# A change to a kernel

A Trainium2 kernel in raw Bass. Each change is traced through the code before it is run; then its result is given, and at the end why.

## The inputs

From the reference program:

~~~python
kernel_name = 'mk_vit_tower_cls_d2_tok_img256_r4_4430fb'
~~~

The reference program's inputs, by name, type and shape:

~~~text
x: float32 [32, 1, 224, 224]
cls_tok: float32 [1, 1, 64]
L0_tok_W: float32 [64, 49]
L0_tok_b: float32 [64]
L0_tok_pos: float32 [1, 1024, 64]
L0_attn_wq: float32 [64, 64]
L0_attn_wk: float32 [64, 64]
L0_attn_wv: float32 [64, 64]
L0_attn_wa: float32 [64, 128]
L0_attn_wg: float32 [64, 64]
L0_attn_wo: float32 [64, 64]
L0_attn_gn_weight: float32 [64]
L0_attn_gn_bias: float32 [64]
L0_attn_bias: float32 [64]
L0_ffn_attention_mask: float32 [8, 1, 1, 1024]
L0_ffn_wr: float32 [64, 1]
L0_ffn_br: float32 [1]
L0_ffn_w1: float32 [64, 256]
L0_ffn_b1: float32 [256]
L0_ffn_w2: float32 [256, 64]
L0_ffn_b2: float32 [64]
L1_attn_W_ih: float32 [64, 64]
L1_attn_W_hh: float32 [64, 64]
L1_attn_b_ih: float32 [64]
L1_attn_b_hh: float32 [64]
L1_ffn_ln1_w: float32 [64]
L1_ffn_ln2_w: float32 [64]
L1_ffn_wq: float32 [64, 64]
L1_ffn_wk: float32 [32, 64]
L1_ffn_wv: float32 [32, 64]
L1_ffn_wo: float32 [64, 64]
L1_ffn_router_w: float32 [8, 64]
L1_ffn_w1: float32 [8, 170, 64]
L1_ffn_w2: float32 [8, 64, 170]
L1_ffn_w3: float32 [8, 170, 64]
~~~

## The kernel

This version passes the check below. Parts that the changes do not touch are left out, as marked.

~~~python
import numpy as np
import concourse.bass as bass
from concourse import mybir
from contextlib import ExitStack
F32 = mybir.dt.float32
BF16 = mybir.dt.bfloat16
ALU = mybir.AluOpType
ACT = mybir.ActivationFunctionType
AX = mybir.AxisListType
B = 32
D = 64
T = 1025
CH = 257
HP = 2 * CH
TP = 2 * HP
PD = 49
KSEL = 511
NH, NKV, HD = 4, 2, 16
TB, NTB = 114, 9
SB, NSB = 128, 8
TC, NTC = 342, 3
TQ = TC * NTC
NE, HID = 8, 170
NTL = -(-NE * HID // 128)
RB = 103
# ... lines 26 to 29 left out
NT = len(TERMS)
class Place:
# ... lines 32 to 35 left out
    def sb(self, ctx, name, shape, dt=F32):
        return ctx.enter_context(self.nc.sbuf_tensor(name, shape, dt))
    def ps(self, ctx, name, shape, dt=F32):
        return ctx.enter_context(self.nc.psum_tensor(name, shape, dt))
    def sem(self, name):
        self.used.append(self.sems.enter_context(self.nc.semaphore(name)))
        return self.used[-1]
# ... lines 43 to 46 left out
            def _(sp):
                for s in used:
                    sp.sem_clear(s)
# ... lines 50 to 53 left out
def mm2(nc, out, lhsT, rhs, start=True, stop=True):
    for c in range(2):
        last = nc.tensor.matmul(out[:, c, 0:CH], lhsT, rhs[:, c, :], start=start, stop=stop)
    return last
# ... lines 58 to 70 left out
        def _(sp):
            for dst, src in dmas:
                sp.dma_start(dst, src).then_inc(ready, 16)
            sp.wait_ge(ready, 16 * len(dmas))
def embed_phase(nc, P, A, H):
    with ExitStack() as c:
# ... lines 77 to 86 left out
        with nc.Block() as block:
            @block.sync
            def _(sp):
                with sp.Fori(0, B // 2) as j:
                    for k in range(2):
                        i = 2 * j + k
                        sp.wait_ge(patch_free, i + 1)
                        sp.dma_start(patch[k][:], patches[:, i, :, :]).then_inc(patch_ready[k], 16)
            @block.tensor
            def _(pe):
                pe.sem_inc(patch_free, 2)
                with pe.Fori(0, B // 2) as j:
                    for k in range(2):
                        i = 2 * j + k
                        pe.wait_ge(patch_ready[k], 16 * j + 16)
                        pe.wait_ge(emb_free, i + 1)
                        last = mm2(nc, emb[k], wtok[:], patch[k])
                        last.then_inc(emb_ready, 1)
                        pe.wait_ge(emb_ready, i + 1)
                        pe.sem_inc(patch_free, 1)
            @block.vector
            def _(dve):
                nc.vector.tensor_scalar(pos[0:64, 1:HP], pos[0:64, 1:HP], tokb[0:64, 0:1], None, ALU.add)
                nc.vector.tensor_scalar(pos[64:128, :], pos[64:128, :], tokb[64:128, 0:1], None,
                                        ALU.add).then_inc(posb_ready, 1)
                dve.wait_ge(posb_ready, 1)
                dve.sem_inc(emb_free, 2)
                pos2 = pos[:].rearrange("p (c n) -> p c n", c=2)
                with dve.Fori(0, B // 2) as j:
                    for k in range(2):
                        i = 2 * j + k
                        dve.wait_ge(emb_ready, i + 1)
                        nc.vector.tensor_tensor(H[:, i, :, :], emb[k][:, :, 0:CH], pos2,
                                                ALU.add).then_inc(emb_free, 1)
def norm_phase(nc, P, name, cst, src, dst, eps, centre, spill=None):
    with ExitStack() as c:
        sq = [P.sb(c, f"{name}_sq{k}", [128, 2, CH]) for k in range(2)]
        lg = [P.sb(c, f"{name}_lg{k}", [128, 2, CH]) for k in range(2)]
        rs = [P.sb(c, f"{name}_rs{k}", [128, 2, CH]) for k in range(2)]
        cen = [P.ps(c, f"{name}_cen{k}", [128, 2, 512]) for k in range(2)]
# ... lines 127 to 182 stand in the diff
        gnb, ab = P.sb(c, "gate_gnb", [128, 1]), P.sb(c, "gate_ab", [128, 1])
        sl = [P.sb(c, f"gate_sl{k}", [128, 2, CH]) for k in range(2)]
        g = [P.ps(c, f"gate_g{k}", [128, 2, 512]) for k in range(2)]
        y = [P.ps(c, f"gate_y{k}", [128, 2, 512]) for k in range(2)]
        load_phase(nc, P, [(wg[:], A["wg"]), (wo[:], A["wo"]), (gnb[:], A["gnb"]), (ab[:], A["attn_b"])], "gate")
        wo_scaled, g_ready, silu_ready = (P.sem(f"gate_{x}") for x in ("wo_scaled", "g_ready", "silu_ready"))
        y_ready, y_added = P.sem("gate_y_ready"), P.sem("gate_y_added")
        with nc.Block() as block:
            @block.tensor
            def _(pe):
                pe.wait_ge(wo_scaled, 1)
                with pe.Fori(0, B // 2) as j:
                    for k in range(2):
                        i = 2 * j + k
                        pe.wait_ge(y_added, i + 1)
                        mm2(nc, g[k], wg[:], XN[:, i, :, :]).then_inc(g_ready, 1)
                    for k in range(2):
                        i = 2 * j + k
                        pe.wait_ge(silu_ready, i + 1)
                        mm2(nc, y[k], wo[:], sl[k]).then_inc(y_ready, 1)
            @block.scalar
            def _(act):
                act.preload_act_table_set("silu_and_others")
                with act.Fori(0, B // 2) as j:
                    for k in range(2):
                        i = 2 * j + k
                        act.wait_ge(g_ready, i + 1)
                        nc.scalar.activation(sl[k][:], g[k][:, :, 0:CH], ACT.Silu).then_inc(silu_ready, 1)
            @block.vector
            def _(dve):
                nc.vector.tensor_scalar(wo[:], wo[:], gnb[:, 0:1], None, ALU.mult).then_inc(wo_scaled, 1)
                dve.sem_inc(y_added, 2)
                with dve.Fori(0, B // 2) as j:
                    for k in range(2):
                        i = 2 * j + k
                        dve.wait_ge(y_ready, i + 1)
                        nc.vector.scalar_tensor_tensor(H[:, i, :, :], y[k][:, :, 0:CH], ab[:, 0:1], H[:, i, :, :],
                                                       ALU.add, ALU.add).then_inc(y_added, 1)
def token_weight_phase(nc, P, A, XN, wr_rows):
    with ExitStack() as c:
# ... lines 223 to 227 left out
        stored = [P.sem(f"wr_stored{k}") for k in range(2)]
        with nc.Block() as block:
            @block.tensor
            def _(pe):
                with pe.Fori(0, B // 2) as j:
                    for k in range(2):
                        i = 2 * j + k
                        pe.wait_ge(w_copied, i + 1)
                        mm2(nc, w[k], wr[:], XN[:, i, :, :]).then_inc(w_ready, 1)
            @block.scalar
            def _(act):
                act.sem_inc(w_copied, 2)
                for k in range(2):
                    act.sem_inc(stored[k], 32)
                with act.Fori(0, B // 2) as j:
                    for k in range(2):
                        i = 2 * j + k
                        act.wait_ge(w_ready, i + 1)
                        act.wait_ge(stored[k], 32 * j + 32)
                        nc.scalar.activation(row[k][:], w[k][:, :, 0:CH], ACT.Identity,
                                             bias=br[:, 0:1]).then_inc(w_copied, 1)
# ... lines 249 to 260 left out
def top_phase(nc, P, wr_rows, sel_rows):
    with ExitStack() as c:
        w = P.sb(c, "top_w", [B, TP])
        left = P.sb(c, "top_left", [B, T + 1])
        most = P.sb(c, "top_most", [B, 8])
        loaded, step, stored = P.sem("top_loaded"), P.sem("top_step"), P.sem("top_stored")
# ... lines 267 to 269 left out
            def _(sp):
                sp.dma_start(w[:], wr_rows.rearrange("b h n -> b (h n)")).then_inc(loaded, 16)
                sp.wait_ge(step, 2 + 128 + 3)
                sp.dma_start(sel_rows.rearrange("b h n -> b (h n)"), w[:]).then_inc(stored, 16)
                sp.wait_ge(stored, 16)
# ... lines 275 to 289 left out
def mlp_phase(nc, P, A, H, XN, sel_rows):
    with ExitStack() as c:
# ... lines 292 to 302 left out
        with nc.Block() as block:
            @block.sync
            def _(sp):
                with sp.Fori(0, B // 2) as j:
                    for k in range(2):
                        i = 2 * j + k
                        sp.wait_ge(y_read, i + 1)
                        for h in range(2):
                            sp.dma_start(sel[k][64 * h:64 * h + 64, :, :].rearrange("p c n -> p (c n)"),
                                         sel_rows[bass.ds(i, 1), h, :].broadcast_to([64, HP]))\
                                .then_inc(sel_ready[k], 16)
# ... lines 314 to 329 left out
            def _(act):
                act.preload_act_table_set("gelu_apprx_tanh_and_others")
                act.sem_inc(gelu_ready, 2)
                with act.Fori(0, B // 2) as j:
                    for k in range(2):
                        i = 2 * j + k
                        for m in range(4):
                            act.wait_ge(u_ready, 4 * i + m + 1)
                            nc.scalar.activation(act_out[k][:, m, :, :], u[m % 2][:, :, 0:CH], ACT.Gelu_apprx_tanh,
                                                 bias=b1[:, m:m + 1]).then_inc(gelu_ready, 1)
            @block.gpsimd
            def _(pool):
                with pool.Fori(0, B // 2) as j:
                    for k in range(2):
                        i = 2 * j + k
                        nc.gpsimd.tensor_tensor(H[:, i, :, :], H[:, i, :, :], XN[:, i, :, :], op=ALU.add)\
                            .then_inc(r_ready, 1)
# ... lines 347 to 364 left out
def rnn_phase(nc, P, A, H, XN):
    with ExitStack() as c:
# ... lines 367 to 373 left out
        with nc.Block() as block:
            @block.tensor
            def _(pe):
                with pe.Fori(0, B // 2) as j:
                    for k in range(2):
                        i = 2 * j + k
                        for q in range(2):
                            nc.tensor.matmul(z[k][:, q, 0:CH], wih[:], XN[:, i, q, :], start=True, stop=False)
                        for q in range(2):
                            pe.wait_ge(tanh_done[q], i + 1)
                            nc.tensor.matmul(z[k][:, q, 0:CH], whh[:], hid[1 - k][:, q, :], start=False, stop=True)\
                                .then_inc(z_ready[q], 1)
# ... lines 386 to 398 left out
            def _(dve):
# ... lines 400 to 403 left out
                with dve.Fori(0, B // 2) as j:
                    for k in range(2):
# ... lines 406 to 408 left out
                        nc.vector.tensor_tensor(H[:, i, :, :], H[:, i, :, :], hid[k][:], ALU.add).then_inc(added, 1)
def qkv_phase(nc, P, A, HN, cst, parts_d, va_d):
    NQK = (NH + NKV) * HD
    with ExitStack() as c:
        wq = P.sb(c, "wqkv", [128, 2, 2, 128])
        ln1 = P.sb(c, "ln1", [128, 1])
        cos, sin = P.sb(c, "cos", [NQK, TP]), P.sb(c, "sin", [NQK, TP])
        qc = [P.sb(c, f"qc{k}", [NQK, TP]) for k in range(2)]
        qs = [P.sb(c, f"qs{k}", [NQK, TP]) for k in range(2)]
        r1 = [P.sb(c, f"r1_{k}", [NQK, TP]) for k in range(2)]
        part = [P.sb(c, f"part{k}", [NQK, 3, TP], BF16) for k in range(2)]
        vt = [P.sb(c, f"vt{k}", [128, TP]) for k in range(2)]
        va = [P.sb(c, f"va{k}", [128, NTB, NH, 32]) for k in range(2)]
        plain = [P.ps(c, f"plain{h}", [128, 2, 512]) for h in range(2)]
        turned = [P.ps(c, f"turned{h}", [128, 512]) for h in range(2)]
        vtp = [P.ps(c, f"vtp{h}", [128, 512]) for h in range(2)]
        load_phase(nc, P, [(wq[:].rearrange("p a b m -> p (a b m)"), A["wqkv"]), (ln1[:], A["ln1"]),
                           (cos[:], A["cos"]), (sin[:], A["sin"])], "qkv")
        w_scaled, ones_set = P.sem("qkv_w_scaled"), P.sem("va_ones")
        plain_ready, turned_ready = P.sem("plain_ready"), P.sem("turned_ready")
        cos_done, sin_done, v_copied = P.sem("cos_done"), P.sem("sin_done"), P.sem("v_copied")
        sum_done, p1_done, d1_done, p2_done, p3_done = (P.sem(x) for x in ("qk_sum", "part1", "rest1", "part2", "part3"))
        v_turned, va_done = P.sem("v_turned"), P.sem("va_done")
        stored = [P.sem(f"qkv_stored{k}") for k in range(2)]
        passed = P.sem("qkv_passed")
        with nc.Block() as block:
            @block.vector
            def _(dve):
                nc.vector.tensor_scalar(wq[:], wq[:], ln1[:, 0:1], None, ALU.mult).then_inc(w_scaled, 1)
                for k in range(2):
                    nc.vector.memset(va[k][:, :, :, HD:32], 1.0).then_inc(ones_set, 1)
                    nc.vector.memset(va[k][:, NTB - 1, :, 0:HD], 0.0).then_inc(ones_set, 1)
                dve.wait_ge(ones_set, 4)
# ... lines 442 to 481 stand in the diff
                with pe.Fori(0, B // 2) as j:
                    for k in range(2):
                        i = 2 * j + k
                        for h in range(2):
                            pe.wait_ge(cos_done, 2 * i + h + 1)
                            pe.wait_ge(v_copied, 2 * i + h + 1)
                            mm2(nc, plain[h], wq[:, h, 0, :], HN[:, i, :, :]).then_inc(plain_ready, 1)
                            for q in range(2):
                                pe.wait_ge(sin_done, 4 * i + 2 * h + q + 1)
                                nc.tensor.matmul(turned[q][0:NQK, 0:CH], wq[:, h, 1, 0:NQK], HN[:, i, q, :],
                                                 start=True, stop=True).then_inc(turned_ready, 1)
                        pe.wait_ge(v_copied, 2 * i + 4)
                        wait_alone(pe, va_done, i + 1, passed)
                        for b in range(NTB):
                            n = min(128, TP - 128 * b)
                            last = nc.tensor.transpose(vtp[k][0:n, 32 * b:32 * b + 32],
                                                       vt[k][96:128, 128 * b:128 * b + n],
                                                       cst["ident"][96:128, 96:128])
                        last.then_inc(v_turned, 1)
# ... lines 501 to 520 stand in the diff
                pool.sem_inc(p3_done, 2)
                with pool.Fori(0, B // 2) as j:
                    for k in range(2):
                        i = 2 * j + k
                        pool.wait_ge(p1_done, i + 1)
                        pool.wait_ge(p3_done, i + 1)
                        nc.gpsimd.tensor_tensor(r1[k][:], qc[k][:], part[k][:, 0, :], op=ALU.subtract)\
                            .then_inc(d1_done, 1)
            @block.sync
            def _(sp):
                for k in range(2):
                    sp.sem_inc(stored[k], 64)
                with sp.Fori(0, B // 2) as j:
                    for k in range(2):
                        i = 2 * j + k
                        sp.wait_ge(va_done, i + 3)
                        sp.dma_start(va_d[bass.ds(i, 1), :, :].rearrange("a p n -> (a p) n"),
                                     va[k][:].rearrange("p b h d -> p (b h d)")).then_inc(stored[k], 16)
                        for m, done in enumerate((p1_done, p2_done, p3_done)):
                            sp.wait_ge(done, i + (3 if m == 2 else 1))
                            sp.dma_start(parts_d[bass.ds(i, 1), m, :, :].rearrange("a p n -> (a p) n"),
                                         part[k][:, m, :]).then_inc(stored[k], 16)
                for k in range(2):
                    sp.wait_ge(stored[k], 64 * (B // 2) + 64)
def load_stacks(sp, parts_d, i, Q, K, arrived):
    for n, (a, b) in enumerate(TERMS):
        sp.dma_start(Q[HD * n:HD * n + HD, :, :],
                     parts_d[bass.ds(i, 1), a, 0:NH * HD, :].rearrange("z (h d) t -> d (z h) t", d=HD))\
            .then_inc(arrived, 16)
        sp.dma_start(K[HD * n:HD * n + HD, :, :],
                     parts_d[bass.ds(i, 1), b, NH * HD:(NH + NKV) * HD, :].rearrange("z (h d) t -> d (z h) t", d=HD))\
            .then_inc(arrived, 16)
def attention_phase(nc, P, A, XN, H, parts_d, va_d, cst):
    NR = HD * NT + 2
    NMX = 2 * NH * NTB
    with ExitStack() as c:
        Q = [P.sb(c, f"aq{k}", [NR, NH, TP], BF16) for k in range(3)]
        K = [P.sb(c, f"ak{k}", [NR, NKV, TP], BF16) for k in range(3)]
# ... lines 559 to 564 stand in the diff
        nm = P.sb(c, "nm", [TB, 2, NH, NTB])
        nmh = P.sb(c, "nmh", [TB, NH, NTB], BF16)
        nmT = [P.sb(c, f"nmT{k}", [NMX, TB], BF16) for k in range(2)]
        free = H[:].rearrange("p b c n -> p (b c n)")
        at = [0]
# ... lines 570 to 572 left out
        V = [carve(NTB * NH * 32).rearrange("p (b n) -> p b n", b=NTB) for _ in range(2)]
        prob = [carve(NH * TC).rearrange("p (h n) -> p h n", h=NH) for _ in range(3)]
        yv, rec, yn, lden = ([carve(TC) for _ in range(2)] for _ in range(4))
        ps = [P.ps(c, f"att_ps{n}", [128, 2, 512]) for n in range(2)]
        mp = [P.ps(c, f"att_mp{n}", [128, 512]) for n in range(2)]
        av = [P.ps(c, f"att_av{n}", [128, 512]) for n in range(2)]
        load_phase(nc, P, [(mask1f[:], A["mask1"]), (mask2f[:], A["mask2"]), (wo[:], A["attn_wo"]),
                           (sel[:], A["attn_sel"])], "att")
        set_up = P.sem("att_set_up")
# ... lines 582 to 587 stand in the diff
                nc.vector.tensor_copy(mask2[:], mask2f[:]).then_inc(set_up, 1)
        stacks_in = [P.sem(f"att_stacks_in{k}") for k in range(3)]
        rest_in = [P.sem(f"att_rest_in{k}") for k in range(2)]
        scored, expd, summed = P.sem("att_scored"), P.sem("att_exp"), P.sem("att_summed")
        mscored, reduced, joined = P.sem("att_mscored"), P.sem("att_reduced"), P.sem("att_joined")
        hi, lo, turned, nm_copied = (P.sem(f"att_{x}") for x in ("hi", "lo", "turned", "nm_copied"))
        y_copied, den_ready, rec_done, y_normed = (P.sem(f"att_{x}") for x in ("y_copied", "den_ready", "rec_done", "y_normed"))
        ln_done, rec_ready, newton = (P.sem(f"att_{x}") for x in ("ln_done", "rec_ready", "newton"))
        o_ready, o_added, passed = P.sem("att_o_ready"), P.sem("att_o_added"), P.sem("att_passed")
        units = []
        for t in range(NTB):
            n = 1 if t < 4 else 2 if t < 8 else 3
            w = TB * (t + 1) // n
            units += [(t, h, z, w * z, w) for h in range(NH) for z in range(n)]
        NU = len(units)
        pieces = [(q, s, max(SB * s, TC * q)) for q in range(NTC) for s in range(NSB + 1) if SB * s < TC * (q + 1)]
        NPC = len(pieces)
# ... lines 605 to 611 stand in the diff
                for u in (2 * p, 2 * p + 1):
                    out.append(("s", u))
                    while not last and m < NU and u >= FIRST_M + m * (LAST_M - FIRST_M) // NU:
                        out.append(("m", m))
                        m += 1
                    if not last and u == LAST_M:
                        out.append(("j", 0))
                    if not last and u == LAST_M + 2:
                        out.append(("t", 0))
                out.append(("w", p - 1))
                for q in range(NTC):
                    if p == ends[q - 1] + 2 if q else p == 1:
# ... lines 624 to 630 stand in the diff
            return out
        MAIN, TAIL = steps(False), steps(True)
        slots = {id(x): [e for e in x if e[0] in "sto"] for x in (MAIN, TAIL)}
        assert len(slots[id(MAIN)]) % 2 == 0 and NU % 2 == 0
        def keys(s):
            return SB if s < NSB else 1
        def every_image(run, before):
            before()
            run(0, 0, 0, 0, 0, MAIN, True)
            with run.eng.Fori(0, (B - 2) // 6) as j:
                for z in range(1, 7):
                    run(6 * j + z, z % 2, 3 * j + z // 2, z % 3, 2 * j + z // 3, MAIN, False)
            run(B - 1, (B - 1) % 2, (B - 1) // 2, (B - 1) % 3, (B - 1) // 3, TAIL, False)
        with nc.Block() as block:
            @block.sync
            def _(sp):
                def load(x, g):
                    load_stacks(sp, parts_d, x, Q[g], K[g], stacks_in[g])
                def rows(x, b, g):
# ... lines 650 to 652 left out
                    for a in range(2):
                        for h in range(NH):
                            r = NTB * (NH * a + h)
                            sp.dma_start(Q[g][HD * NT + a:HD * NT + a + 1, h, 0:TB * NTB].rearrange("p (t n) -> p t n", n=TB),
                                         nmT[b][r:r + NTB, :]).then_inc(rest_in[b], 16)
# ... lines 658 to 673 left out
            def _(pe):
                def top_unit(n, x, g, wait):
# ... lines 676 to 680 left out
                    last = nc.tensor.matmul(slot[0:TB, 0:w], Q[g][0:HD * NT, h, TB * t:TB * t + TB],
                                            K[g][0:HD * NT, h // 2, s:s + w], start=True, stop=not edge)
                    if edge:
                        last = nc.tensor.matmul(slot[0:TB, w - TB:w], cst["ident16"][0:TB, 0:TB],
# ... lines 685 to 695 left out
                def image(i, b, half, g, third, order, first):
                    mine = slots[id(order)]
                    def slot_free(n):
                        kind, what = mine[n - 2] if n >= 2 else slots[id(MAIN)][n - 2]
# ... lines 700 to 706 left out
                    def score(slot, u):
                        q, s, t0 = pieces[u // 2]
                        kv, w, m = u % 2, TC * (q + 1) - t0, keys(s)
                        for z in range(2):
                            a, e = t0 - SB * s, min(SB, TC * (q + 1) - SB * s)
                            edge = a < SB and s < NSB
                            last = nc.tensor.matmul(slot[0:m, z, 0:w], K[g][:, kv, SB * s:SB * s + m],
                                                    Q[g][:, 2 * kv + z, t0:t0 + w], start=True, stop=not edge)
                            if edge:
                                last = nc.tensor.matmul(slot[0:m, z, 0:e - a], cst["ident16"], mask2[:, a:e],
                                                        start=False, stop=True)
                        last.then_inc(scored, 1)
                    def weigh(p):
# ... lines 720 to 726 left out
                        for h in range(NH):
                            last = nc.tensor.matmul(av[x][32 * h:32 * h + 32, t0 - TC * q:TC],
# ... lines 729 to 735 left out
                    def project(slot, q):
                        x, t0 = (NTC * b + q) % 2, TC * (q % NTC)
                        pe.wait_ge(y_normed, NTC * i + q + 3)
                        for hf in range(2):
                            a, e = max(t0, HP * hf), min(t0 + TC, HP * hf + HP)
                            if a < e:
                                last = nc.tensor.matmul(slot[64 * hf:64 * hf + 64, 0, a - t0:e - t0],
# ... lines 743 to 772 left out
            def _(act):
                act.preload_act_table_set("natural_log_exp_and_others")
                def image(i, b, half, g, third, order, first):
                    n = 0
                    for kind, u in order:
# ... lines 778 to 784 left out
                        if kind == "s":
                            q, s, t0 = pieces[u // 2]
                            kv, w, m = u % 2, TC * (q + 1) - t0, keys(s)
                            act.wait_ge(scored, NEX * i + u + 1)
                            if kv == 0:
                                act.wait_ge(summed, NPC * i + u // 2 + 1)
                            nc.scalar.activation(prob[(u // 2) % 3][0:m, 2 * kv:2 * kv + 2, 0:w],
                                                 ps[n % 2][0:m, :, 0:w], ACT.Exp, scale=0.25).then_inc(expd, 1)
                        n += kind in "sto"
                image.eng = act
                every_image(image, lambda: act.sem_inc(expd, NEX))
            @block.vector
            def _(dve):
# ... lines 798 to 807 left out
                def join(x):
# ... lines 809 to 814 left out
                    nc.vector.tensor_scalar(nmh[:], mT, -1.0, None, ALU.mult).then_inc(hi, 1)
                    dve.wait_ge(hi, 2 * x + 1)
                    nc.vector.tensor_copy(nm[:, 0, :, :], nmh[:]).then_inc(hi, 1)
                    nc.vector.scalar_tensor_tensor(nm[:, 1, :, :], mT, -1.0, nmh[:], ALU.mult, ALU.subtract)\
                        .then_inc(lo, 1)
                def copy_turned(slot, x, b):
                    dve.wait_ge(turned, x + 1)
                    nc.vector.tensor_copy(nmT[b][:], slot[0:NMX, 0, 0:TB]).then_inc(nm_copied, 1)
# ... lines 823 to 829 stand in the diff
                    join(0)
                    copy_turned(ps[1], 0, 0)
                def image(i, b, half, g, third, order, first):
                    n = 0
                    for kind, what in order:
                        slot = ps[n % 2]
                        n += kind in "sto"
                        if first and kind in "wdro" and what < 0:
                            continue
                        if kind == "m":
                            reduce(what, i + 1)
                        elif kind == "j":
                            join(i + 1)
                        elif kind == "t":
                            copy_turned(slot, i + 1, 1 - b)
                        elif kind == "w" and what % NPC in ends:
                            q = pieces[what][0] if what >= 0 else -1
                            x = (NTC * b + q) % 2
                            dve.wait_ge(summed, NPC * i + what + 1 + 3)
                            dve.wait_ge(y_normed, NTC * i + q + 1)
                            nc.vector.tensor_copy(yv[x], av[x][:, 0:TC]).then_inc(y_copied, 1)
                        elif kind == "r":
# ... lines 852 to 863 stand in the diff
                            flatx = XN[:, img, :, :].rearrange("p c n -> p (c n)")
                            for hf in range(2):
                                a, e = max(t0, HP * hf), min(t0 + TC, HP * hf + HP)
                                if a < e:
                                    r, cs = slice(64 * hf, 64 * hf + 64), slice(a - HP * hf, e - HP * hf)
                                    last = nc.vector.tensor_tensor(flatx[r, cs], flatx[r, cs],
                                                                   slot[r, 0, a - t0:e - t0], ALU.add)
                            last.then_inc(o_added, 1)
# ... lines 872 to 877 stand in the diff
    with ExitStack() as c:
        rw, ln2 = P.sb(c, "rw", [128, E2]), P.sb(c, "ln2r", [128, 1])
        lg = [P.sb(c, f"lg{k}", [E2, NB_ * RB]) for k in range(2)]
        LT = P.sb(c, "LT", [RB, B, NB_ * E2])
        load_phase(nc, P, [(rw[:], A["rw"]), (ln2[:], A["ln2"])], "router")
        w_scaled, lg_ready, lg_copied, turned, lt_copied = (P.sem(f"rt_{x}") for x in
                                                            ("w_scaled", "lg_ready", "lg_copied", "turned", "lt_copied"))
        passed = P.sem("rt_passed")
        with ExitStack() as cc:
            lp = [P.ps(cc, f"rt_lp{k}", [E2, 2, 512]) for k in range(2)]
            tp = [P.ps(cc, f"rt_tp{k}", [RB, 512]) for k in range(2)]
            with nc.Block() as block:
                @block.vector
                def _(dve):
                    nc.vector.tensor_scalar(rw[:], rw[:], ln2[:, 0:1], None, ALU.mult).then_inc(w_scaled, 1)
                    for k in range(2):
                        nc.vector.memset(lg[k][:, HP:NB_ * RB], 0.0).then_inc(lg_copied, 1)
                    dve.sem_inc(lt_copied, 2)
                    with dve.Fori(0, B // 2) as j:
                        for k in range(2):
# ... lines 898 to 900 left out
                            nc.vector.tensor_copy(lg[k][:, 0:HP].rearrange("p (c n) -> p c n", c=2),
                                                  lp[k][:, :, 0:CH]).then_inc(lg_copied, 1)
                @block.tensor
                def _(pe):
                    pe.wait_ge(w_scaled, 1)
                    with pe.Fori(0, B // 2) as j:
                        for k in range(2):
                            i = 2 * j + k
                            pe.wait_ge(lg_copied, i + 1)
                            mm2(nc, lp[k], rw[:], FL[:, i, :, :]).then_inc(lg_ready, 1)
                        for k in range(2):
# ... lines 912 to 914 left out
                            for b in range(NB_):
                                last = nc.tensor.transpose(tp[k][:, E2 * b:E2 * b + E2], lg[k][:, RB * b:RB * b + RB],
# ... lines 917 to 919 left out
                def _(act):
                    with act.Fori(0, B // 2) as j:
                        for k in range(2):
                            i = 2 * j + k
                            act.wait_ge(turned, i + 1)
                            nc.scalar.activation(LT[:, i, :], tp[k][:, 0:NB_ * E2], ACT.Copy).then_inc(lt_copied, 1)
# ... lines 926 to 940 left out
                def _(act):
                    act.preload_act_table_set("exp_and_others")
                    act.wait_ge(e_ready, 1)
                    nc.scalar.activation(pr, pr, ACT.Exp).then_inc(e_done, 1)
# ... lines 945 to 981 left out
            staged, turned2, copied, stored = (P.sem(f"we_{x}") for x in ("staged", "turned", "copied", "stored"))
# ... lines 983 to 985 left out
                def _(act):
                    with act.Fori(0, B // 2) as j:
                        for k in range(2):
                            i = 2 * j + k
                            act.wait_ge(copied, i + 1)
                            nc.scalar.activation(st[:, k, :], LT[:, i, :], ACT.Copy).then_inc(staged, 1)
                @block.tensor
                def _(pe):
                    with pe.Fori(0, B // 2) as j:
                        for k in range(2):
                            i = 2 * j + k
                            pe.wait_ge(staged, i + 1)
                            nc.tensor.transpose(wp[k][:], st[:, k, :], cst["ident"][0:RB, 0:RB]).then_inc(turned2, 1)
                @block.vector
                def _(dve):
                    dve.sem_inc(copied, 2)
                    with dve.Fori(0, B // 2) as j:
                        for k in range(2):
                            i = 2 * j + k
                            dve.wait_ge(turned2, i + 1)
                            nc.vector.tensor_copy(WT[:, i, :], wp[k][:]).then_inc(copied, 1)
                    dve.wait_ge(copied, B + 2)
                    cut(nc, cut_done, dve, WT[:], parts[:, 0], rest[:], parts[:, 1], parts[:, 2], 0)
                @block.sync
                def _(sp):
                    for a, n in ((0, 1), (1, 3), (2, 4)):
                        sp.wait_ge(cut_done, n)
                        for b in range(NB_):
                            sp.dma_start(we_d[a, :, :, RB * b:RB * b + RB], parts[E2 * b:E2 * b + E2, a, :, :])\
                                .then_inc(stored, 16)
                    sp.wait_ge(stored, 16 * 3 * NB_)
# ... lines 1017 to 1057 left out
        stored = [P.sem(f"ex_stored{n}") for n in range(2)]
# ... lines 1059 to 1115 left out
                        def second(t, q):
                            if q == 0:
                                pe.wait_ge(weighted, NU * i + 2 * t + 2 + 4)
                                if t == 0:
                                    pe.wait_ge(y_read, i + 1)
                            for h in range(2):
                                last = nc.tensor.matmul(y[64 * h:64 * h + 64, q, 0:CH], w2[:, t, :],
                                                        hu[2 * (t % 2) + h][:, q, :], start=t == 0, stop=t == NTL - 1)
                            if q == 1:
                                last.then_inc(down, 1)
# ... lines 1126 to 1188 left out
        P = Place(nc)
        H = P.sb(ctx, "H", [128, B, 2, CH])
        XN = P.sb(ctx, "XN", [128, B, 2, CH])
        ident, centre, average = (P.sb(ctx, n, [128, 128]) for n in ("ident", "centre", "average"))
        ident16 = P.sb(ctx, "ident16", [128, 128], BF16)
        cst = {"ident": ident, "centre": centre[:], "average": average[:], "ident16": ident16[:]}
# ... lines 1195 to 1205 left out
            def _(dve):
                nc.vector.tensor_copy(ident16[:], ident[:]).then_inc(ident_cast, 1)
# ... lines 1208 to 1273 left out
    both = np.stack([wqkv, wqkv[:, turn]], 1)
# ... lines 1275 to 1300 left out
    r["cos"] = np.tile(np.cos(ang), (NH + NKV, 1)).astype(np.float32)
    r["sin"] = np.tile(np.sin(ang) * sign, (NH + NKV, 1)).astype(np.float32)
# ... lines 1303 to 1327 left out
~~~

## The check

Each version is built for the chip and then run in the instruction-level simulator with its race detector on. The run must end, and the outputs must be finite and agree with the reference within bounds. A version can fail by a data race, a semaphore race, a deadlock, NaN or inf, wrong values, a read of memory that it has not written, or a refusal by the build. The simulator fills memory that was never written with NaN and refuses most reads of bytes that still belong to an earlier tile. The race detector takes semaphore waits and drains, with what follows from them, as order. Queue order serves between TensorE's matmuls and transposes, except in the row-tile case below; on another engine it does not order a compute instruction's write after an earlier compute instruction's read, whatever the distance. It also counts as data races, when nothing orders them, two engines on one PSUM bank and 32-partition quadrant, reads included; two matmuls from different row tiles of one tiling mode into one bank and quadrant; and two Pool instructions in which different Q7 cores both read or both write the same 16 partitions, the cores being counted from each operand's start partition. A wait on an engine's compute instruction covers its earlier compute instructions. Most reads of SBUF or PSUM bytes last written under another tensor's name are refused, padding included.

## Change 1, to the kernel above

~~~diff
--- before.py
+++ after.py
@@ -127,56 +127,69 @@
         var = [P.ps(c, f"{name}_var{k}", [128, 2, 512]) for k in range(2)]
         centred, squared, var_ready = (P.sem(f"{name}_{x}") for x in ("centred", "squared", "var_ready"))
         var_read, rstd_ready, normed = (P.sem(f"{name}_{x}") for x in ("var_read", "rstd_ready", "normed"))
-        spilled = P.sem(f"{name}_spilled")
+        spilled, copied = P.sem(f"{name}_spilled"), P.sem(f"{name}_copied")
         with nc.Block() as block:
             if spill is not None:
                 @block.sync
                 def _(sp):
                     sp.dma_start(spill, src[:].rearrange("p b c n -> p (b c n)")).then_inc(spilled, 16)
                     sp.wait_ge(spilled, 16)
+            def staged(eng, first, second):
+                first(0, 0)
+                with eng.Fori(0, B // 2 - 1) as j:
+                    for k in range(2):
+                        first(2 * j + k + 1, 1 - k)
+                        second(2 * j + k, k)
+                first(B - 1, 1)
+                second(B - 2, 0)
+                second(B - 1, 1)
             @block.tensor
             def _(pe):
-                with pe.Fori(0, B // 2) as j:
+                def centre_it(i, k):
                     if centre:
-                        for k in range(2):
-                            i = 2 * j + k
-                            pe.wait_ge(normed, i + 1)
-                            mm2(nc, cen[k], cst["centre"], src[:, i, :, :]).then_inc(centred, 1)
-                    for k in range(2):
-                        i = 2 * j + k
                         pe.wait_ge(squared, i + 1)
-                        pe.wait_ge(var_read, i + 1)
-                        mm2(nc, var[k], cst["average"], sq[k]).then_inc(var_ready, 1)
+                        pe.wait_ge(copied, i + 1)
+                        mm2(nc, cen[k], cst["centre"], src[:, i, :, :]).then_inc(centred, 1)
+                def variance(i, k):
+                    pe.wait_ge(squared, i + 3)
+                    pe.wait_ge(var_read, i + 1)
+                    mm2(nc, var[k], cst["average"], sq[k]).then_inc(var_ready, 1)
+                staged(pe, centre_it, variance)
             @block.scalar
             def _(act):
+                def square(i, k):
+                    if centre:
+                        act.wait_ge(centred, i + 1)
+                        nc.scalar.activation(sq[k][:], cen[k][:, :, 0:CH], ACT.Square).then_inc(squared, 1)
+                def root(i, k):
+                    act.wait_ge(var_ready, i + 1)
+                    nc.scalar.activation(lg[k][:], var[k][:, :, 0:CH], ACT.Ln, bias=eps).then_inc(var_read, 1)
+                    act.wait_ge(var_read, i + 3)
+                    act.wait_ge(normed, i + 1)
+                    nc.scalar.activation(rs[k][:], lg[k][:], ACT.Exp, scale=-0.5).then_inc(rstd_ready, 1)
                 act.preload_act_table_set("natural_log_exp_and_others")
                 act.sem_inc(var_read, 2)
-                with act.Fori(0, B // 2) as j:
-                    for k in range(2):
-                        i = 2 * j + k
-                        if centre:
-                            act.wait_ge(centred, i + 1)
-                            nc.scalar.activation(sq[k][:], cen[k][:, :, 0:CH], ACT.Square).then_inc(squared, 1)
-                        else:
-                            nc.scalar.activation(sq[k][:], src[:, i, :, :], ACT.Square).then_inc(squared, 1)
-                    for k in range(2):
-                        i = 2 * j + k
-                        act.wait_ge(var_ready, i + 1)
-                        nc.scalar.activation(lg[k][:], var[k][:, :, 0:CH], ACT.Ln, bias=eps).then_inc(var_read, 1)
-                    for k in range(2):
-                        i = 2 * j + k
-                        act.wait_ge(var_read, i + 3)
-                        act.wait_ge(normed, i + 1)
-                        nc.scalar.activation(rs[k][:], lg[k][:], ACT.Exp, scale=-0.5).then_inc(rstd_ready, 1)
+                staged(act, square, root)
             @block.vector
             def _(dve):
+                def take(i, k):
+                    if centre:
+                        dve.wait_ge(centred, i + 1)
+                        nc.vector.tensor_copy(dst[:, i, :, :], cen[k][:, :, 0:CH]).then_inc(copied, 1)
+                    else:
+                        dve.wait_ge(normed, i + 1)
+                        nc.vector.tensor_tensor(sq[k][:], src[:, i, :, :], src[:, i, :, :], ALU.mult)\
+                            .then_inc(squared, 1)
+                def scale(i, k):
+                    dve.wait_ge(rstd_ready, i + 1)
+                    if centre:
+                        dve.wait_ge(copied, i + 3)
+                    left = (dst if centre else src)[:, i, :, :]
+                    nc.vector.tensor_tensor(dst[:, i, :, :], left, rs[k][:], ALU.mult).then_inc(normed, 1)
                 dve.sem_inc(normed, 2)
-                with dve.Fori(0, B // 2) as j:
-                    for k in range(2):
-                        i = 2 * j + k
-                        dve.wait_ge(rstd_ready, i + 1)
-                        left = cen[k][:, :, 0:CH] if centre else src[:, i, :, :]
-                        nc.vector.tensor_tensor(dst[:, i, :, :], left, rs[k][:], ALU.mult).then_inc(normed, 1)
+                dve.sem_inc(squared, 2)
+                dve.sem_inc(copied, 2)
+                staged(dve, take, scale)
 def gate_phase(nc, P, A, H, XN):
     with ExitStack() as c:
         wg, wo = P.sb(c, "gate_wg", [128, 128]), P.sb(c, "gate_wo", [128, 128])
@@ -442,40 +455,50 @@
                 dve.sem_inc(cos_done, 2)
                 dve.sem_inc(sin_done, 2)
                 dve.sem_inc(va_done, 2)
-                with dve.Fori(0, B // 2) as j:
-                    for k in range(2):
-                        i = 2 * j + k
-                        for h in range(2):
-                            for q in range(2):
-                                s = slice(HP * h + CH * q, HP * h + CH * q + CH)
-                                if q == 0:
-                                    dve.wait_ge(plain_ready, 2 * i + h + 1)
-                                    if h == 0:
-                                        dve.wait_ge(p3_done, i + 1)
-                                    last = nc.vector.tensor_tensor(
-                                        qc[k][:, HP * h:HP * h + HP].rearrange("p (c n) -> p c n", c=2),
-                                        plain[h][0:NQK, :, 0:CH],
-                                        cos[:, HP * h:HP * h + HP].rearrange("p (c n) -> p c n", c=2), ALU.mult)
-                                    last.then_inc(cos_done, 1)
-                                dve.wait_ge(turned_ready, 4 * i + 2 * h + q + 1)
-                                nc.vector.tensor_tensor(qs[k][:, s], turned[q][0:NQK, 0:CH], sin[:, s],
-                                                        ALU.mult).then_inc(sin_done, 1)
-                        dve.wait_ge(v_turned, i + 1)
-                        dve.wait_ge(stored[k], 64 * j + 64)
-                        vv = vtp[k][:, 0:NSB * 32].rearrange("p (b g d) -> p b g d", b=NSB, g=NKV)
-                        for r in range(2):
-                            nc.vector.tensor_copy(
-                                va[k][:, 0:NSB, r:NH:2, 0:HD], vv)
-                            last = nc.vector.tensor_copy(
-                                va[k][0:4, NSB, r:NH:2, 0:HD],
-                                vtp[k][0:4, NSB * 32:NTB * 32].rearrange("p (g d) -> p g d", g=NKV))
-                        last.then_inc(va_done, 1)
-                        dve.wait_ge(cos_done, 2 * i + 4)
-                        dve.wait_ge(sin_done, 4 * i + 6)
-                        nc.vector.tensor_tensor(qc[k][:], qc[k][:], qs[k][:], ALU.add).then_inc(sum_done, 1)
-                        dve.wait_ge(p2_done, i + 1)
-                        nc.vector.tensor_tensor(part[k][:, 2, :], r1[k][:], part[k][:, 1, :],
-                                                ALU.subtract).then_inc(p3_done, 1)
+                def turn_parts(i, j, k):
+                    for h in range(2):
+                        for q in range(2):
+                            s = slice(HP * h + CH * q, HP * h + CH * q + CH)
+                            if q == 0:
+                                dve.wait_ge(plain_ready, 2 * i + h + 1)
+                                if h == 0:
+                                    dve.wait_ge(p3_done, i + 1)
+                                nc.vector.tensor_tensor(
+                                    qc[k][:, HP * h:HP * h + HP].rearrange("p (c n) -> p c n", c=2),
+                                    plain[h][0:NQK, :, 0:CH],
+                                    cos[:, HP * h:HP * h + HP].rearrange("p (c n) -> p c n", c=2),
+                                    ALU.mult).then_inc(cos_done, 1)
+                            dve.wait_ge(turned_ready, 4 * i + 2 * h + q + 1)
+                            nc.vector.tensor_tensor(qs[k][:, s], turned[q][0:NQK, 0:CH], sin[:, s],
+                                                    ALU.mult).then_inc(sin_done, 1)
+                    dve.wait_ge(cos_done, 2 * i + 4)
+                    dve.wait_ge(sin_done, 4 * i + 6)
+                    nc.vector.tensor_tensor(qc[k][:], qc[k][:], qs[k][:], ALU.add).then_inc(sum_done, 1)
+                def third_part(i, k):
+                    dve.wait_ge(p2_done, i + 1)
+                    nc.vector.tensor_tensor(part[k][:, 2, :], r1[k][:], part[k][:, 1, :],
+                                            ALU.subtract).then_inc(p3_done, 1)
+                def copy_v(i, j, k):
+                    dve.wait_ge(v_turned, i + 1)
+                    dve.wait_ge(stored[k], 64 * j + 64)
+                    vv = vtp[k][:, 0:NSB * 32].rearrange("p (b g d) -> p b g d", b=NSB, g=NKV)
+                    for r in range(2):
+                        nc.vector.tensor_copy(va[k][:, 0:NSB, r:NH:2, 0:HD], vv)
+                        last = nc.vector.tensor_copy(
+                            va[k][0:4, NSB, r:NH:2, 0:HD],
+                            vtp[k][0:4, NSB * 32:NTB * 32].rearrange("p (g d) -> p g d", g=NKV))
+                    last.then_inc(va_done, 1)
+                def image(i, j, k):
+                    turn_parts(i, j, k)
+                    third_part(i - 1, 1 - k)
+                    copy_v(i, j, k)
+                turn_parts(0, 0, 0)
+                copy_v(0, 0, 0)
+                with dve.Fori(0, B // 2 - 1) as j:
+                    image(2 * j + 1, j, 1)
+                    image(2 * j + 2, j + 1, 0)
+                image(B - 1, B // 2 - 1, 1)
+                third_part(B - 1, 1)
             @block.tensor
             def _(pe):
                 pe.wait_ge(w_scaled, 1)
@@ -501,20 +524,31 @@
             @block.scalar
             def _(act):
                 act.sem_inc(v_copied, 2)
-                with act.Fori(0, B // 2) as j:
-                    for k in range(2):
-                        i = 2 * j + k
-                        for h in range(2):
-                            act.wait_ge(plain_ready, 2 * i + h + 1)
-                            act.wait_ge(va_done, i + 1)
-                            nc.scalar.activation(
-                                vt[k][96:128, HP * h:HP * h + HP].rearrange("p (c n) -> p c n", c=2),
-                                plain[h][96:128, :, 0:CH], ACT.Copy).then_inc(v_copied, 1)
-                        act.wait_ge(sum_done, i + 1)
-                        act.wait_ge(stored[k], 64 * j + 64)
-                        nc.scalar.activation(part[k][:, 0, :], qc[k][:], ACT.Copy).then_inc(p1_done, 1)
-                        act.wait_ge(d1_done, i + 3)
-                        nc.scalar.activation(part[k][:, 1, :], r1[k][:], ACT.Copy).then_inc(p2_done, 1)
+                def copy_v(i, k):
+                    for h in range(2):
+                        act.wait_ge(plain_ready, 2 * i + h + 1)
+                        act.wait_ge(va_done, i + 1)
+                        nc.scalar.activation(
+                            vt[k][96:128, HP * h:HP * h + HP].rearrange("p (c n) -> p c n", c=2),
+                            plain[h][96:128, :, 0:CH], ACT.Copy).then_inc(v_copied, 1)
+                def first_part(i, j, k):
+                    act.wait_ge(sum_done, i + 1)
+                    act.wait_ge(stored[k], 64 * j + 64)
+                    nc.scalar.activation(part[k][:, 0, :], qc[k][:], ACT.Copy).then_inc(p1_done, 1)
+                def second_part(i, k):
+                    act.wait_ge(d1_done, i + 3)
+                    nc.scalar.activation(part[k][:, 1, :], r1[k][:], ACT.Copy).then_inc(p2_done, 1)
+                def image(i, j, k):
+                    copy_v(i, k)
+                    second_part(i - 1, 1 - k)
+                    first_part(i, j, k)
+                copy_v(0, 0)
+                first_part(0, 0, 0)
+                with act.Fori(0, B // 2 - 1) as j:
+                    image(2 * j + 1, j, 1)
+                    image(2 * j + 2, j + 1, 0)
+                image(B - 1, B // 2 - 1, 1)
+                second_part(B - 1, 1)
             @block.gpsimd
             def _(pool):
                 pool.sem_inc(d1_done, 2)
@@ -559,6 +593,7 @@
         mask1, mask2 = P.sb(c, "mask1", [TB, TB], BF16), P.sb(c, "mask2", [128, 128], BF16)
         mask1f, mask2f = P.sb(c, "mask1f", [TB, TB]), P.sb(c, "mask2f", [128, 128])
         wo, sel = P.sb(c, "attn_wo", [128, D]), P.sb(c, "attn_sel", [128, 128])
+        two = P.sb(c, "two", [128, TC])
         mx = P.sb(c, "mx", [TB, NTB, NH])
         m2 = P.sb(c, "mx2", [TB, 4, NH, 2])
         m3 = P.sb(c, "mx3", [TB, NH * 3])
@@ -582,6 +617,7 @@
         with nc.Block() as block:
             @block.vector
             def _(dve):
+                nc.vector.memset(two[:], 2.0).then_inc(set_up, 1)
                 for k in range(3):
                     nc.vector.memset(K[k][HD * NT:NR, :, :], 1.0).then_inc(set_up, 1)
                 nc.vector.tensor_copy(mask1[:], mask1f[:]).then_inc(set_up, 1)
@@ -605,7 +641,7 @@
         NEX = 2 * NPC
         ends = [max(p for p in range(NPC) if pieces[p][0] == q) for q in range(NTC)]
         S_IN, R_IN = 16 * 2 * NT, 16 * (2 * NH + 1)
-        FIRST_M, LAST_M = 1, NEX - 11
+        FIRST_M, LAST_M = 1, NEX - 15
         def steps(last):
             out, m = [], 0
             for p in range(NPC):
@@ -624,7 +660,7 @@
                         out.append(("d", q - 1))
                     if p == ends[q - 1] + 3 if q else p == 2:
                         out.append(("r", q - 1))
-                    if p == ends[q - 1] + 4 if q else p == 3:
+                    if p == ends[q - 1] + 5 if q else p == 4:
                         out.append(("o", q - 1))
             if last:
                 out += [("w", NPC - 1), ("d", NTC - 1), ("r", NTC - 1), ("o", NTC - 1)]
@@ -823,7 +859,6 @@
                 def before():
                     dve.sem_inc(summed, 3)
                     dve.sem_inc(rec_done, 2)
-                    dve.sem_inc(y_normed, 2)
                     dve.sem_inc(o_added, NTC)
                     for n in range(NU):
                         reduce(n, 0)
@@ -852,12 +887,6 @@
                             x = (NTC * b + what) % 2
                             dve.wait_ge(rec_ready, NTC * i + what + 1)
                             nc.vector.tensor_tensor(lden[x], rec[x], av[x][:, 0:TC], ALU.mult).then_inc(rec_done, 1)
-                            dve.wait_ge(rec_done, NTC * i + what + 3)
-                            nc.vector.scalar_tensor_tensor(rec[x], lden[x], -2.0, rec[x], ALU.add, ALU.mult)\
-                                .then_inc(newton, 1)
-                            dve.wait_ge(newton, NTC * i + what + 1)
-                            nc.vector.scalar_tensor_tensor(yn[x], rec[x], -1.0, yv[x], ALU.mult, ALU.mult)\
-                                .then_inc(y_normed, 1)
                         elif kind == "o":
                             dve.wait_ge(o_ready, NTC * i + what + 1)
                             img, t0 = (i if what >= 0 else i - 1), TC * (what % NTC)
@@ -872,6 +901,19 @@
                 image.eng = dve
                 every_image(image, before)
                 dve.wait_ge(o_added, NTC * B + NTC)
+            @block.gpsimd
+            def _(pool):
+                def image(i, b, half, g, third, order, first):
+                    for kind, q in order:
+                        if kind == "r" and not (first and q < 0):
+                            x = (NTC * b + q) % 2
+                            pool.wait_ge(rec_done, NTC * i + q + 3)
+                            nc.gpsimd.tensor_tensor(lden[x], two[:], lden[x], op=ALU.subtract).then_inc(newton, 1)
+                            nc.gpsimd.tensor_tensor(rec[x], rec[x], yv[x], op=ALU.mult).then_inc(newton, 1)
+                            pool.wait_ge(newton, 2 * (NTC * i + q) + 4)
+                            nc.gpsimd.tensor_tensor(yn[x], rec[x], lden[x], op=ALU.mult).then_inc(y_normed, 1)
+                image.eng = pool
+                every_image(image, lambda: pool.sem_inc(y_normed, 2))
 def router_phase(nc, P, A, FL, cst, we_d):
     E2 = 2 * NE
     NB_ = 5
~~~

### Trace

1. The hunks in order.
 - norm_phase: adds semaphore `copied`. A helper `staged` pipelines PE, ACT and DVE by one image. Centred values are copied to `dst` by DVE, and squares without centring move from ACT to DVE. Touches `sq`, `lg`, `rs`, `cen`, `var`, `dst`.
 - qkv DVE: `third_part(i-1)` now runs between `turn_parts(i)` and `copy_v(i)`.
 - qkv ACT: `second_part(i-1)` now runs after `copy_v(i)` and before `first_part(i)`.
 - attention: new `two` [128, TC] F32, memset with `set_up` +1. LAST_M goes from NEX-11 to NEX-15, and the "o" step comes one p later.
 - attention DVE: drops the `y_normed` seed and the Newton tail. A Pool block takes both over, and `newton` now counts 2 per item.

2. norm, centre=True. Seeds: `squared` 2, `copied` 2, `normed` 2, `var_read` 2. PE `centre_it(0)` waits squared>=1 and copied>=1, which the seeds meet. In the loop at j=0, k=0, `centre_it(1,1)` waits for 2, also met by seeds. `variance(0,0)` waits squared>=3, that is Square(0). `centre_it(2,0)` waits squared>=3 and copied>=3, so Square(0) and copy(0) have read cen[0]. Last calls: first(31,1), second(30,0), second(31,1); the loop ran j=0..14, giving first 1..30 and second 0..29. Counts close, and the k values match parity.

3. Is cen[k] read by ACT Square and DVE tensor_copy at once a PSUM collision? ACT `square` waits `centred, i+1` and reads `cen[k][:, :, 0:CH]`. DVE `take` waits `centred, i+1` and reads the same `cen[k][:, :, 0:CH]`. Neither waits for the other. `squared` is waited on by PE only when centre holds, and `copied` by PE and by DVE `scale`. ACT never waits on `copied`, and DVE `take` has no wait on `squared`. The check counts two engines on one bank and quadrant as a data race, reads included, and the Trainium skill's PSUM page lists ScalarE-read with VectorE-read among the colliding pairs. So the centred path needs an order between these two reads.

4. Could an order follow indirectly? For image 0, both reads wait only for `centred >= 1`. In this block ACT has done nothing before but a table preload and a seed, and DVE nothing but seeds. cen[0] is [128, 2, 512] F32: two banks, each read on all four quadrants. The Square and the copy start together on the same increment. For image 2, PE waited for both old reads, and that again releases both at once. No order exists.

5. Is centre=True used at all? The calling lines are left out. `centre` is a parameter, and the kernel holds `centre` and `average` matrices in `cst`. The old code branched `src[:, i, :, :]` against `cen`. `qkv_phase` scales `wq` by `ln1` and the router by `ln2`, beside other norms. A constant matrix `centre` built for `mm2(nc, cen[k], cst["centre"], ...)` has no other printed use, so at least one call with centre=True is the natural reading, though its line is not printed.

6. The old code's order for the same bank: Square waited `centred`, and DVE read cen after `rstd_ready`, which follows Square through the variance. So the old readers were ordered; the new ones are not.

7. norm, centre=False. DVE `take(i)` waits normed>=i+1 and writes sq[k]; PE `variance(i-2)` read sq[k] earlier. normed counts 2+images, so normed>=i+1 means scale(i-2) completed, after rstd_ready(i-2), after var_ready(i-2). That closes the reuse. `variance(i)` waits squared>=i+3, seeds 2 plus i+1 squares: right. For centre=True, Square(i) overwrites sq[k]: it waits centred>=i+1, and ACT's own root(i-2) precedes it with a wait on var_ready(i-1), so it is ordered. `rs[k]` is written after normed>=i+1 and `lg[k]` after Exp(i-2) on the same engine. For that write after read, root(i)'s Ln waits var_ready(i+1), from PE after squared>=i+3, from Square(i), issued on ACT after Exp(i-2); a wait on an engine's compute instruction covers its earlier compute instructions, so Exp(i-2) is covered. With centre=False, squared(i) follows normed(i-2), which follows Exp(i-2). Both close.

8. qkv DVE and ACT order. ACT image 1: copy_v(1) needs plain_ready and va_done>=2 (seed 2). second_part(0) needs d1_done>=3, from Pool after p1_done>=1, from first_part(0). first_part(1) needs sum_done>=2, from DVE turn_parts(1). DVE turn_parts(1) needs p3_done>=2 (seed 2) and plain(1), which PE issues after v_turned(0); that transpose waits v_copied>=4. DVE third_part(0) waits p2_done>=1, which ACT gives after copy_v(1); copy_v(1) needs only plain_ready(1), so PE moves on cos_done, sin_done and v_copied. Image 2: turn_parts(2) waits p3_done>=3, and third_part(0) was issued before. copy_v(2) on ACT waits va_done>=3, from DVE copy_v(0). No cycle.

9. qkv data. Does turn_parts(2) overwrite qc[0] while ACT or Pool still reads it? p3_done>=3 follows p2_done(0), d1_done(0) and p1_done(0): closed. first_part(i) overwrites part[k][:,0] after stored[k]>=64*j+64, which covers the previous stores. Pool writes r1[k] for image i after p3_done>=i+1. All ordered.

10. Attention. `two` is 342*4 = 1368 bytes per partition. It is written on DVE with `set_up` +1 in the setup Block, which ends before the main Block. Pool operands lden, rec, yv, yn and two are all SBUF; the three `tensor_tensor` calls are legal F32 forms. Pool writes lden, then rec; the third waits newton>=2*(NTC*i+q)+4. The first item is i=0, q=0 with 2 increments, while q=-1 at i=1 gives item 2: 2*(3-1)+4 = 8?

11. That value needs correcting for the first item: 2*0+4 = 4 with only 2 increments done would hang, unless `newton` counts otherwise. `first and q < 0` skips only q<0 in image 0. What are the q values in steps? The printed condition `if p == ends[q - 1] + 3 if q else p == 2` appends ("r", q - 1), so for q=0 it is what=-1, for q=1 it is 0, for q=2 it is 1. Image 0 skips -1, so the first item is q=0 with rec_done>=3 (seed 2 plus 1). Newton after its two ops is 2, yet the wait is for 4. The old wait `newton, NTC * i + what + 1` was for 1 at this item, with no printed seed for it. A seed of `newton` in any left-out line is not visible: `before` on DVE is printed and seeds only summed, rec_done and o_added; Pool seeds y_normed only.

12. Does anything else raise `newton`? In the left-out ACT and PE parts, the old scheme needed exactly 1 after the first increment, so a seed of 2 there would have made the old wait vacuous and raced rec. On the printed lines, then, Pool at image 0, q=0 waits for 4 with 2 present, stops, `y_normed` stays at 2, PE `project` waits y_normed>=3 and the run cannot end.

13. Ranking. The attention wait is a certain stall on the printed lines, but it sits behind the norm before it. The norm's unordered reads of `cen` come earlier in program order if a centred norm runs before attention; `HN` in `qkv_phase` is a normalised input scaled by ln1 alone. Which norms centre is not printed. If only a later norm centres, the stall comes first. A ln1 or ln2 weight without a bias points to uncentred norms around attention and the MoE, while an earlier ViT tower with gates and an rnn would use the centred form, before the qkv phase by definition order.

14. Forecast: the file places norm, gate, token weights, top, mlp and rnn before qkv and attention, so a centred norm of that first part would meet the `cen` collision on its first image, where Square and tensor_copy are released by one increment. The version is expected to fail by a data race on a PSUM bank, with the Pool's wait on `newton` a hang behind it.

Verdict before the run: it fails with a data race (chance of passing: 3 in 100).

### Result

The version failed with a data race.

~~~text
PsumBankConflict: PSUM bank conflict (core 0): Activation READ(n1_cen0) and the earlier DVE READ(n1_cen0) both use PSUM bank 0, partitions 0-31, and nothing orders them: the earlier instruction is DVE instruction #36 and engine Activation is only synchronized with DVE instructions through #35.
Prior Instruction I-367 : DVE TensorCopy wait:S[n1_centred]>=1 out=[dt.float32@XN_set:[[16448, 128], [1, 514]]] in=[dt.float32@n1_cen0_set:[[1024, 128], [512, 2], [1, 257]]]  update:S[n1_copied]++1
Current Instruction I-317 : ACT Activation wait:S[n1_centred]>=1 out=[dt.float32@n1_sq0_set:[[514, 128], [1, 514]]] in=[dt.float32@n1_cen0_set:[[1024, 128], [512, 2], [1, 257]], 0, 1, 0] func=ActivationFunctionType.Square  update:S[n1_squared]++1
  Fil
~~~

## Trying a fix

Step 3 found it. Image 0's Square (I-317) and `take`'s TensorCopy (I-367) read `n1_cen0`, each waiting only `n1_centred`>=1. The copy must follow `squared` i+3. Step 11's `newton` wait, 4 against 2 increments present, needs +2.

~~~diff
--- before.py
+++ after.py
@@ -176,4 +176,5 @@
                     if centre:
                         dve.wait_ge(centred, i + 1)
+                        dve.wait_ge(squared, i + 3)
                         nc.vector.tensor_copy(dst[:, i, :, :], cen[k][:, :, 0:CH]).then_inc(copied, 1)
                     else:
@@ -911,5 +912,5 @@
                             nc.gpsimd.tensor_tensor(lden[x], two[:], lden[x], op=ALU.subtract).then_inc(newton, 1)
                             nc.gpsimd.tensor_tensor(rec[x], rec[x], yv[x], op=ALU.mult).then_inc(newton, 1)
-                            pool.wait_ge(newton, 2 * (NTC * i + q) + 4)
+                            pool.wait_ge(newton, 2 * (NTC * i + q) + 2)
                             nc.gpsimd.tensor_tensor(yn[x], rec[x], lden[x], op=ALU.mult).then_inc(y_normed, 1)
                 image.eng = pool
~~~

With two seeds, `squared` at i+3 means Square(i) has finished, so the copy's read of `cen[k]` follows it. ACT issues square(i+1) before root(i), and DVE take(i+1) before scale(i), so the new wait closes no cycle. The `newton` wait now counts exactly two increments per item. What remains is a left-out wait around `lden`, `rec` or `set_up`, and space for `two`; both are moderate risks. Chance of passing: 80 in 100.

The patched version passed the check.

The run confirms that the check finds no race or stall once both lines are in; the patched version was not run on a chip. The patch cures the fault: the Square and the copy of one image now take turns on `cen[k]`. It gives up only their overlap there, which the rule forbids. The `newton` hunk was not run alone. The forecast's risk for `lden`, `rec` and `set_up` was a guess at left-out lines.

## Why change 1 failed

The rule comes from the check's text: two engines on one PSUM bank and quadrant need an order, reads included. Waiting for the same matmul gives both readers a start and no order between them.

Before the change DVE read `cen` in its final multiply, after `rstd_ready`, which follows the variance and so the Square.

The fault is one that a chip can meet too: the PSUM page of the Trainium skill reports ScalarE-read with VectorE-read on one bank and quadrant raising PSUM_COLLISION on 20 of 20 executes, and colliding readers mostly getting wrong data.

The trace in hindsight. Step 3 decided the case and step 4 closed off an indirect order. In step 3, "`squared` is waited on by PE only when centre holds" is true only if it means that, with centre, PE is the only engine that waits on it; read as a limit on PE it is false, since `variance` waits `squared, i + 3` in both forms.

Step 5 inferred a centred call whose line is not printed. `cen` is allocated in both forms, but only the centred branches read it, so the two reads of n1_cen0 in the message settle that the norm that failed is centred.

Steps 11 and 12 hold on the printed lines: the first item makes two `newton` increments, and `2 * (NTC * i + q) + 4` asks for 4. The patched version asks for + 2 and passes, which bears out the count; the stall itself was not run. The patched version leaves `set_up` untouched and passes.

Step 7 holds, though it writes counts and images alike: in "root(i-2) precedes it with a wait on var_ready(i-1)" the i-1 is the count, `var_ready` >= i-1, which means image i-2; in the staged order `square(i, k)` does follow root(i-2).

Step 8's "which PE issues after v_turned(0)" is sound as queue order.

To carry over. When a change lets a second engine access a PSUM bank and quadrant, check that waits order the two accesses, directly or through other instructions. A wait of both for the same matmul is not enough, since even two reads of one bank and quadrant collide.
